# A change to a kernel

A Trainium2 kernel in raw Bass. Each change is traced through the code before it is run; then its result is given, and at the end why.

## The inputs

From the reference program:

~~~python
kernel_name = 'mk_early_fusion_embed_d1_tok_img256_r4_3d9cda'
~~~

The reference program's inputs, by name, type and shape:

~~~text
x: float32 [8, 3, 224, 224]
x_txt: int32 [8, 77]
L0_tok_ln1_g: float32 [192]
L0_tok_ln1_b: float32 [192]
L0_tok_W1: float32 [192, 64]
L0_tok_b1: float32 [64]
L0_tok_ln2_g: float32 [64]
L0_tok_ln2_b: float32 [64]
L0_tok_Wp1: float32 [64, 64]
L0_tok_bp1: float32 [64]
L0_tok_lnp_g: float32 [64]
L0_tok_lnp_b: float32 [64]
L0_tok_Wp2: float32 [64, 64]
L0_tok_bp2: float32 [64]
L0_txt_tables: float32 [18, 1025, 64]
L0_attn_ln_gamma: float32 [64]
L0_attn_ln_beta: float32 [64]
L0_attn_W_qkv: float32 [768, 64]
L0_attn_W_gate: float32 [256, 64]
L0_attn_b_gate: float32 [256]
L0_attn_W_final: float32 [64, 256]
L0_attn_b_final: float32 [64]
L0_ffn_attention_mask: float32 [8, 1, 1, 1024]
L0_ffn_wr: float32 [64, 1]
L0_ffn_br: float32 [1]
L0_ffn_w1: float32 [64, 256]
L0_ffn_b1: float32 [256]
L0_ffn_w2: float32 [256, 64]
L0_ffn_b2: float32 [64]
~~~

## The kernel

This version passes the check below. Parts that the changes do not touch are left out, as marked.

~~~python
from contextlib import ExitStack
import numpy as np
import concourse.bass as bass
from concourse import mybir
from concourse.alu_op_type import AluOpType as ALU
F32 = mybir.dt.float32
BF16 = mybir.dt.bfloat16
I32 = mybir.dt.int32
ACT = mybir.ActivationFunctionType
AX = mybir.AxisListType
RMAX = bass.bass_isa.ReduceOp.max
B = 8
C, HW, PS = 3, 224, 8
GR = HW // PS
NI = GR * GR
L = 77
NU = NI + L
SEQ = 3 * NI + L
T = 7
PI, PT = NI // T, L // T
P = PI + PT
QW = GR // T
D = 64
# ... lines 24 to 26 left out
HQ = 4
# ... lines 28 to 30 left out
SIZES = range(3, 21)
NS = len(SIZES)
# ... lines 33 to 35 left out
KP = 96
BANK = 512
W4 = 4 * P
# ... lines 39 to 53 stand in the diff
    "first": body_jobs(True, False),
    "steady": body_jobs(True, True),
    "last": body_jobs(False, True),
    "epilogue": [j for s in sorted(FFN_JOBS) for j in FFN_JOBS[s]],
}
def slots_of(body):
    at = [(n - len(BODIES[body])) % SLOTS for n in range(len(BODIES[body]))]
# ... lines 61 to 77 left out
def build(nc, x, x_txt, p, out):
    ctx = ExitStack()
    with ctx:
        def sb(name, shape, dt=F32):
            return ctx.enter_context(nc.sbuf_tensor(name, shape, dt))
        def sem(name):
            return ctx.enter_context(nc.semaphore(name))
# ... lines 85 to 88 left out
        before = sb("before", [128, P])
# ... lines 90 to 130 left out
        x2 = sb("x2", [P, T, D])
        x2T = sb("x2T", [KP, NI])
        y2 = x2
# ... lines 134 to 138 left out
        uT = sb("uT", [KP, NU])
        nT = sb("nT", [KP, NU])
        qparts = sb("qparts", [128, 3, NU], BF16)
        kparts = sb("kparts", [128, 3, NU], BF16)
        rest = {k: sb(f"rest_{k}", [128, NU]) for k in "qk"}
        qs = [sb(f"qs{g}", [128, HQ, 2, NU], BF16) for g in range(2)]
        ks = [sb(f"ks{g}", [128, HQ, 2, NU], BF16) for g in range(2)]
        v = [sb(f"v{g}", [P, T, HQ * DH]) for g in range(2)]
        gate = [sb(f"gate{g}", [128, NU]) for g in range(2)]
        e_flat = sb("e_flat", [128, 2 * HQ * NU])
# ... lines 149 to 154 left out
        negmax = sb("negmax", [P, 2, HQ])
        s_all = sb("s_all", [P, 2, HQ])
        s_txt = sb("s_txt", [P, 2, HQ])
        den = sb("den", [P, 2, HQ])
        rden = sb("rden", [P, 2, HQ])
# ... lines 160 to 163 left out
        wT = sb("wT", [KP, NU])
# ... lines 165 to 192 left out
        ids_now_ready = sem("ids_now_ready")
        rows_in = sem("rows_in")
        text_ready = sem("text_ready")
# ... lines 196 to 201 stand in the diff
        silu_ready = sem("silu_ready")
        u_ready = sem("u_ready")
        n_ready = sem("n_ready")
        hub_ready = sem("hub_ready")
        q_top_ready = sem("q_top_ready")
        k_top_ready = sem("k_top_ready")
        q_mid_ready = sem("q_mid_ready")
        k_mid_ready = sem("k_mid_ready")
        q_parts_ready = sem("q_parts_ready")
        k_parts_ready = sem("k_parts_ready")
        q_placed = sem("q_placed")
        k_placed = sem("k_placed")
        negmax_ready = sem("negmax_ready")
# ... lines 215 to 221 left out
        gelu_ready = sem("gelu_ready")
# ... lines 223 to 228 left out
        def wait(eng, s, value):
            if not (isinstance(value, int) and value <= 0):
                eng.wait_ge(s, value)
        def settle(eng):
            eng.sem_inc(settled)
        class Job:
# ... lines 235 to 240 left out
            def wait_filled(self, eng):
                eng.wait_ge(filled[self.k], self.n + 1)
            def wait_drained(self, eng):
                eng.wait_ge(drained[self.k], self.n + 1)
            def fill(self, ins):
                ins.then_inc(filled[self.k], 1)
            def drain(self, ins):
                ins.then_inc(drained[self.k], 1)
# ... lines 249 to 254 left out
            def sync(self):
                if self.n:
                    self.eng.wait_ge(self.sem, self.n)
# ... lines 258 to 269 left out
        def pieces(n):
            return [(a, min(n, a + BANK)) for a in range(0, n, BANK)]
# ... lines 272 to 279 left out
        def _(sp):
# ... lines 281 to 318 left out
            sp.wait_ge(consts_ready, 1)
# ... lines 320 to 322 left out
            load_w(col[0:D, 7:8], p["L0_ffn_wr"], True)
            load_w(col[D:D + 1, 7:8], one(p["L0_ffn_br"]), True)
# ... lines 325 to 342 stand in the diff
                    load(h_all[PI:P, b, t, :], text[t:L:T, :], text_placed)
            def store(b):
                for c in range(3):
                    sp.wait_ge(out_ready, 3 * b + c + 1)
                    n = P if c == 2 else PI
                    load(out[b, c * NI:c * NI + n * T, :].rearrange("(p t) d -> p t d", t=T), o_c[c][0:n, :, :], stored)
            def prologue():
                sp.wait_ge(patches_normed, 1)
# ... lines 351 to 353 left out
            def iteration(body, b, nxt, prev):
                place_quad(b, 1, 2 * b + 1)
                if nxt:
                    sp.wait_ge(patches_normed, b + 2)
# ... lines 358 to 368 left out
        def _(pool):
# ... lines 370 to 391 left out
            step(pool.affine_select(out=images[:, :], in_=images[:, :], compare_op=ALU.is_gt, fill=0.0,
                                     base=PI, pattern=[[0, P]], channel_multiplier=-1))
            step(pool.affine_select(out=v_weight[:, :], in_=v_weight[:, :], compare_op=ALU.is_gt, fill=0.5,
# ... lines 395 to 404 stand in the diff
                        in_offset=bass.IndirectOffsetOnAxis(ap=ids_now[:, n:n + 1], axis=0)).then_inc(rows_in, 16)
            def finish_rstd(k, b, parts):
# ... lines 407 to 412 left out
            def make_hub(b):
# ... lines 414 to 416 left out
                pool.tensor_tensor(h_all[:, b, :, :], h_all[:, b, :, :],
                                   bf_rep[0:P, :].unsqueeze(1).to_broadcast([P, T, D]), ALU.add).then_inc(hub_ready, 1)
            def low_part(parts, k, mid_ready, parts_ready, turn):
                pool.wait_ge(mid_ready, turn + 1)
                pool.tensor_tensor(parts[:, 2, :], rest[k][:, :], parts[:, 1, :], ALU.subtract).then_inc(parts_ready, 1)
            def low_parts(turn):
                low_part(qparts, "q", q_mid_ready, q_parts_ready, turn)
                low_part(kparts, "k", k_mid_ready, k_parts_ready, turn)
            def make_base(b):
                pool.wait_ge(w_ready, b + 1)
                wait(pool, out_ready, 3 * b)
                pool.tensor_tensor(base[:, :, :], h2[:, :, :], w[:, :, :], ALU.add).then_inc(base_ready, 1)
# ... lines 429 to 439 left out
            def finish(body, c, b):
                pool.wait_ge(take_ready, b + 1)
                Job(body, "C5", c).wait_drained(pool)
                wait(pool, stored, 48 * b)
                for k in range(3):
                    if k:
                        pool.wait_ge(out_ready, 3 * b + k)
                    else:
                        wait(pool, out_ready, 3 * b)
                    chain(pool.tensor_tensor(o_c[k][:, :, :], ys[:, :, :],
                                             take[:, k, :].unsqueeze(2).to_broadcast([P, T, D]), ALU.mult))
                    chain.sync()
# ... lines 452 to 458 stand in the diff
                finish_rstd("n", 0, P)
                make_hub(0)
# ... lines 461 to 479 stand in the diff
                    finish_rstd("u", b + 1, P)
                    finish_rstd("n", b + 1, P)
                if prev:
# ... lines 483 to 498 left out
        def _(act):
            chain = Chain(act, "act_chain")
            def copy(dst, src, **kw):
                return act.activation(dst, src, ACT.Copy, **kw)
            def evict(body, name, b, dst, rows_, parts):
                j = Job(body, name, b)
                j.wait_filled(act)
                j.drain(fold(copy, dst, j.tile, rows_, parts))
            def prepare_weights():
# ... lines 508 to 535 left out
                j.drain(copy(wqkv[D:D + 1, INNER:3 * INNER], j.tile[0:1, INNER:3 * INNER]))
                j = Job("prologue", "W7", 0)
                j.wait_filled(act)
                j.drain(copy(ids[:, :, :], j.tile[0:L, 0:NS * B].rearrange("p (n b) -> p n b", n=NS)))
            def evict_patches(body, b):
                for k, name in enumerate(("A1", "A2")):
                    evict(body, name, b, pnT[0:FC, k, :], FC, PI)
            def silu(body, b):
                j = Job(body, "A6", b)
                j.wait_filled(act)
                j.drain(fold(lambda o, i: act.activation(o, i, ACT.Identity, scale=col[0:D, 2:3], bias=col[0:D, 3:4]),
                             zT[:, :], j.tile, D, PI))
                j.wait_drained(act)
                act.activation(x3T[0:D, :], zT[:, :], ACT.Tanh, scale=0.5).then_inc(silu_in_ready, 1)
            def evict_tokens(body, b, dst_b):
# ... lines 551 to 563 stand in the diff
                j.drain(act.activation(v[g][:, :, :], j.tile[0:P, 0:T * HQ * DH].rearrange("p (t n) -> p t n", t=T),
                                       ACT.Copy, scale=v_weight[0:P, :]))
            def gates(body, b, g):
# ... lines 567 to 578 stand in the diff
                act.wait_ge((q_parts_ready, k_parts_ready)[g], turn)
                j.drain(copy(hz[g][:, :], j.tile[:, 0:NU]))
            def gelu_tanh(b, g):
                act.wait_ge(gelu_arg_ready, 2 * b + g + 1)
                act.activation(hT[g][:, :], hT[g][:, :], ACT.Tanh, scale=0.7978845608028654).then_inc(gelu_tanh_ready, 1)
            def evict_route(body, c, b):
                j = Job(body, "C2", c)
                j.wait_filled(act)
                wait(act, cand_ready, b)
                j.drain(copy(route[:, :], j.tile[0:P, 0:NU]))
# ... lines 589 to 595 stand in the diff
                evict("prologue", "A9", 0, nT[0:D, :], D, P)
                top_parts("prologue", 0, 0, 0)
                evict_values("prologue", 0, 0)
                gates("prologue", 0, 0)
# ... lines 600 to 640 stand in the diff
                evict_route(body, b, b)
                gelu_z(body, b, 0, 2 * b + 2)
                gelu_z(body, b, 1, 2 * b + 2)
                gelu_tanh(b, 0)
# ... lines 645 to 647 left out
        def _(dve):
            chain = Chain(dve, "dve_chain")
            def stats(k, b, src, parts):
# ... lines 651 to 658 left out
            def normalize(k, b, dst, src, parts):
# ... lines 660 to 667 left out
            def patch_stats(b):
                dve.wait_ge(patches_in, 16 * QW * C * (b + 1))
                stats("p", b, patch_tile, PI)
# ... lines 671 to 685 stand in the diff
                                         op0=ALU.add, op1=ALU.mult).then_inc(silu_ready, 1)
            def pick_ids(b):
                wait(dve, rows_in, 16 * NS * b)
                dve.tensor_copy(ids_now[:, :], ids[:, :, b]).then_inc(ids_now_ready, 1)
            def sum_text(b):
                dve.wait_ge(rows_in, 16 * NS * (b + 1))
                wait(dve, text_placed, 16 * T * b)
                chain(dve.tensor_reduce(out=text[:, :], in_=rows[:, :, :].rearrange("p n d -> p d n"), axis=AX.X, op=ALU.add))
                chain.sync()
                dve.tensor_scalar(text[:, :], text[:, :], 1.0 / (NS + 1), None, ALU.mult).then_inc(text_ready, 1)
            def u_stats(body, c, b):
                Job(body, "A7", c).wait_drained(dve)
                dve.wait_ge(text_placed, 16 * T * (b + 1))
                stats("u", b, lambda t: h_all[:, b, t, :], P)
            def u_norm(b):
                wait(dve, hub_ready, b)
                normalize("u", b, lambda t: u[:, t, :], lambda t: h_all[:, b, t, :], P).then_inc(u_ready, 1)
            def n_stats(b):
                dve.wait_ge(u_ready, b + 1)
# ... lines 705 to 736 stand in the diff
            def gate_output(b, g):
                dve.wait_ge(av_done, b * STEPS + T * (g + 1))
                dve.scalar_tensor_tensor(out=og[g][:, :], in0=gate[g][:, :], scalar=1.0, in1=o_acc[:, 0:NU],
                                         op0=ALU.add, op1=ALU.mult).then_inc(o_drained, 1)
            def add_residual(body, c, b):
# ... lines 742 to 744 left out
                wait(dve, base_ready, b)
                j.drain(dve.tensor_tensor(h2[:, :, :], j.tile[0:P, 0:T * D].rearrange("p (t d) -> p t d", t=T),
                                          h_all[:, b, :, :], ALU.add))
            def w_stats(body, c, b):
                Job(body, "F", c).wait_drained(dve)
                stats("w", b, lambda t: h2[:, t, :], P)
            def w_norm(b):
                normalize("w", b, lambda t: w[:, t, :], lambda t: h2[:, t, :], P).then_inc(w_ready, 1)
            def own_route(body, c):
# ... lines 754 to 757 left out
            def count_above(tiles):
                for t in tiles:
                    chain.sync()
                    chain(dve.tensor_scalar(cmp[:, :], route[:, :], w_tok[:, t:t + 1], 0.0, ALU.is_gt, ALU.add,
                                            accum_out=cnt_all[:, t:t + 1]))
                    chain.sync()
                    chain(dve.tensor_reduce(out=cnt_txt[:, t:t + 1],
                                            in_=cmp[:, :].rearrange("p (t q) -> p t q", t=T)[:, :, PI:P],
                                            axis=AX.XY, op=ALU.add))
            def candidates(b):
# ... lines 768 to 777 left out
            def tied_tokens(b):
# ... lines 779 to 783 left out
            def selection(body, c, b):
# ... lines 785 to 805 left out
            def gelu_product(b, g):
                dve.wait_ge(gelu_tanh_ready, 2 * b + g + 1)
                dve.scalar_tensor_tensor(out=hT[g][:, :], in0=hT[g][:, :], scalar=1.0, in1=hz[g][:, :],
                                         op0=ALU.add, op1=ALU.mult).then_inc(gelu_ready, 1)
# ... lines 810 to 815 left out
            def hash_text():
# ... lines 817 to 832 left out
                for k in range(2, SIZES[-1] + 1):
                    now, last = k % 2, (k + 1) % 2
# ... lines 835 to 852 left out
            def bias_rows():
# ... lines 854 to 856 left out
                j.drain(dve.tensor_tensor(w1[FC:FC + 1, 1, :], j.tile[0:1, 0:D], row[0:1, 0:D], ALU.add))
                j = Job("prologue", "W6", 0)
                j.wait_filled(dve)
                j.drain(dve.tensor_tensor(wp1[D:D + 1, :], j.tile[0:1, 0:D], row[0:1, D:2 * D], ALU.add))
            def prologue():
                patch_stats(0)
                hash_text()
                patch_norm(0)
# ... lines 865 to 950 stand in the diff
                w_norm(b)
                own_route(body, b)
                count_above(range(T))
                candidates(b)
# ... lines 955 to 961 left out
        def _(pe):
            def job(body, name, c):
                j = Job(body, name, c)
                j.wait_free(pe)
                return j
# ... lines 967 to 1015 left out
            def patch_transposes(body, c, b):
                pe.wait_ge(patches_normed, b + 1)
                for k, name in enumerate(("A1", "A2")):
                    transposes(job(body, name, c), lambda t: pn[:, t, k * FC:(k + 1) * FC], PI, FC)
# ... lines 1020 to 1040 stand in the diff
                if g == 0:
                    Job(body, "A9", c).wait_drained(pe)
                for i, name in enumerate("qk"):
                    a = i * INNER + g * 128
                    project(job(body, f"{name}{g}", c), 128, wqkv[:, a:a + 128], nT)
            def values_gates(body, c, g):
                j = job(body, f"v{g}", c)
                a = 2 * INNER + g * 128
                for t in range(T):
                    ins = pe.matmul(j.tile[0:P, t * 128:(t + 1) * 128], nT[:, t * P:(t + 1) * P], wqkv[:, a:a + 128],
# ... lines 1051 to 1069 stand in the diff
                if t == 0:
                    wait(pe, o_drained, 2 * b + s // T)
                for a, z in pieces(NU):
                    for h in range(HQ):
# ... lines 1074 to 1077 left out
            def output_projection(body, c, b):
                pe.wait_ge(o_drained, 2 * (b + 1))
                token_major(job(body, "F", c), P, [(og[g][:, :], wfinal[:, g, :]) for g in range(2)])
            def w_transposes(body, c, b):
                pe.wait_ge(w_ready, b + 1)
                transposes(job(body, "C1", c), lambda t: w[:, t, :], P, D)
            def routing(body, c):
                Job(body, "C1", c).wait_drained(pe)
                project(job(body, "C2", c), P, wroute[:, :], wT)
            def hidden(body, c, g):
                project(job(body, f"C{3 + g}", c), 128, wh[:, g * 128:(g + 1) * 128], wT)
            def route_transposes(body, c):
                Job(body, "C2", c).wait_drained(pe)
# ... lines 1091 to 1095 left out
            def ffn_out(body, c, b):
                pe.wait_ge(gelu_ready, 2 * (b + 1))
                token_major(job(body, "C5", c), P, [(hT[g][:, :], wy[:, g, :]) for g in range(2)])
            def count_ties(body, c, b):
                pe.wait_ge(tied_ready, b + 1)
                j = job(body, "C6", c)
                pe.matmul(j.tile[0:P, 0:1], before[0:P, :], tied_sum[:, :], start=True, stop=True)
                j.fill(pe.matmul(j.tile[0:P, 1:2], images[0:P, :], tied_sum[:, :], start=True, stop=True))
            def prologue():
# ... lines 1105 to 1159 stand in the diff
                        attend(b - 1, STEPS - 1)
            def epilogue(body, b):
                attend(b, STEPS - 1)
# ... lines 1163 to 1190 left out
~~~

## The check

Each version is built for the chip and then run in the instruction-level simulator with its race detector on. The run must end, and the outputs must be finite and agree with the reference within bounds. A version can fail by a data race, a semaphore race, a deadlock, NaN or inf, wrong values, a read of memory that it has not written, or a refusal by the build. The simulator fills memory that was never written with NaN and refuses most reads of bytes that still belong to an earlier tile. The race detector takes semaphore waits and drains, with what follows from them, as order. Queue order serves between TensorE's matmuls and transposes, except in the row-tile case below; on another engine it does not order a compute instruction's write after an earlier compute instruction's read, whatever the distance. It also counts as data races, when nothing orders them, two engines on one PSUM bank and 32-partition quadrant, reads included; two matmuls from different row tiles of one tiling mode into one bank and quadrant; and two Pool instructions in which different Q7 cores both read or both write the same 16 partitions, the cores being counted from each operand's start partition. A wait on an engine's compute instruction covers its earlier compute instructions. Most reads of SBUF or PSUM bytes last written under another tensor's name are refused, padding included.

## Change 1, to the kernel above

~~~diff
--- before.py
+++ after.py
@@ -39,15 +39,18 @@
 SLOTS = 3
 STEPS = 2 * T
 PARTS = [((0, 0), (0, 2)), ((0, 1), (1, 2)), ((1, 0), (2, 0)), ((1, 1), (2, 1))]
-PATCH_JOBS = {2: ["A1", "A2"], 3: ["A3"], 4: ["A4"], 5: ["A5"], 6: ["A6"], 7: ["A7"], 9: ["A8", "A9"],
-              10: ["q0", "k0"], 11: ["v0", "g0"]}
-OWN_JOBS = {0: ["q1", "k1"], 2: ["v1", "g1"]}
-FFN_JOBS = {2: ["F"], 4: ["C1"], 5: ["C2"], 6: ["C3", "C2b"], 7: ["C4"], 10: ["C5"], 11: ["C6"]}
+PATCH_JOBS = {(1, 1): ["A1", "A2"], (2, 0): ["A3"], (3, 3): ["A4"], (4, 2): ["A5"], (6, 1): ["A6"], (7, 2): ["A7"],
+              (9, 2): ["A8"], (10, 1): ["A9"], (11, 0): ["q0", "k0"], (11, 3): ["v0", "g0"]}
+OWN_JOBS = {(0, 1): ["q1", "k1"], (3, 0): ["v1", "g1"]}
+FFN_JOBS = {(1, 3): ["F"], (4, 0): ["C1"], (5, 0): ["C2"], (5, 1): ["C3"], (6, 0): ["C2b"], (7, 0): ["C4"],
+            (10, 2): ["C5"], (11, 1): ["C6"]}
 def body_jobs(nxt, prev):
     names = []
     for s in range(STEPS):
-        names += [f"s{s}.{h}" for h in range(HQ)]
-        names += (FFN_JOBS.get(s, []) if prev else []) + OWN_JOBS.get(s, []) + (PATCH_JOBS.get(s, []) if nxt else [])
+        for h in range(HQ):
+            at = (s, h)
+            names += [f"s{s}.{h}"]
+            names += (FFN_JOBS.get(at, []) if prev else []) + OWN_JOBS.get(at, []) + (PATCH_JOBS.get(at, []) if nxt else [])
     return names
 BODIES = {
     "prologue": ["W1", "W2", "W3", "W4", "W5", "W6", "W7"] + [j for s in sorted(PATCH_JOBS) for j in PATCH_JOBS[s]],
@@ -196,6 +199,8 @@
         text_placed = sem("text_placed")
         patches_in = sem("patches_in")
         patches_normed = sem("patches_normed")
+        x_normed = sem("x_normed")
+        y_normed = sem("y_normed")
         var_ready = {k: sem(f"var_ready_{k}") for k in mv}
         rstd_ready = {k: sem(f"rstd_ready_{k}") for k in mv}
         silu_in_ready = sem("silu_in_ready")
@@ -325,18 +330,22 @@
             load_w(wh[0:D, :], p["L0_ffn_w1"])
             load_w(wh[D:D + 1, :], one(p["L0_ffn_b1"]))
             assert count[0] == NW + 7
-            def place(parts, dst, side, s):
+            def place(parts, dst, side, blocks, s):
                 for h in range(HQ):
-                    for r, passes in enumerate(PARTS):
-                        i, j = passes[0][side], passes[1][side]
+                    for r in blocks:
+                        i, j = PARTS[r][0][side], PARTS[r][1][side]
                         src = parts[DH * h:DH * h + DH, i:j + 1:max(j - i, 1), :] if j > i else \
                             parts[DH * h:DH * h + DH, i:i + 1, :].to_broadcast([DH, 2, NU])
                         load(dst[DH * r:DH * r + DH, h, :, :], src, s)
             def place_quad(b, g, turn):
+                sp.wait_ge(q_mid_ready, turn + 1)
+                place(qparts, qs[g], 0, (0, 1), q_placed)
+                sp.wait_ge(k_mid_ready, turn + 1)
+                place(kparts, ks[g], 1, (2, 3), k_placed)
                 sp.wait_ge(q_parts_ready, turn + 1)
-                place(qparts, qs[g], 0, q_placed)
+                place(qparts, qs[g], 0, (2, 3), q_placed)
                 sp.wait_ge(k_parts_ready, turn + 1)
-                place(kparts, ks[g], 1, k_placed)
+                place(kparts, ks[g], 1, (0, 1), k_placed)
             def place_text(b):
                 sp.wait_ge(text_ready, b + 1)
                 for t in range(T):
@@ -395,10 +404,10 @@
                                      base=PI, pattern=[[0, 1]], channel_multiplier=-1))
             pool.memset(ys[:, :, :], 0.0).then_inc(consts_ready, 1)
             pool.wait_ge(consts_ready, 1)
-            def gather(b):
+            def gather(b, sizes):
                 pool.wait_ge(ids_now_ready, b + 1)
                 settle(pool)
-                for n in range(NS):
+                for n in sizes:
                     pool.indirect_dma_start(
                         out=rows[:, n, :], out_offset=None,
                         in_=p["L0_txt_tables"].rearrange("n r d -> (n r) d"),
@@ -452,7 +461,7 @@
                     pool.tensor_tensor(o_c[k][:, :, :], o_c[k][:, :, :], base[:, :, :], ALU.add).then_inc(out_ready, 1)
             def prologue():
                 finish_rstd("p", 0, PI)
-                gather(0)
+                gather(0, range(NS))
                 finish_rstd("x", 0, PI)
                 finish_rstd("y", 0, PI)
                 finish_rstd("u", 0, P)
@@ -461,19 +470,19 @@
                 low_parts(0)
             def iteration(body, b, nxt, prev):
                 chain.restart()
-                low_parts(2 * b + 1)
                 if nxt:
-                    gather(b + 1)
                     finish_rstd("p", b + 1, PI)
+                    gather(b + 1, range(0, NS // 2))
                 if prev:
                     finish_rstd("w", b - 1, P)
                 if nxt:
                     finish_rstd("x", b + 1, PI)
-                if prev:
-                    make_base(b - 1)
+                    gather(b + 1, range(NS // 2, NS))
+                low_parts(2 * b + 1)
                 if nxt:
                     finish_rstd("y", b + 1, PI)
                 if prev:
+                    make_base(b - 1)
                     gelu_arg(body, b, 0)
                     gelu_arg(body, b, 1)
                 if nxt:
@@ -551,13 +560,21 @@
                 j = Job(body, "A7", b)
                 j.wait_filled(act)
                 j.drain(copy(h_all[0:PI, dst_b, :, :], j.tile[0:PI, 0:T * D].rearrange("p (t d) -> p t d", t=T)))
+            def evict_embedded(body, name, b):
+                j = Job(body, name, b)
+                j.wait_filled(act)
+                j.drain(copy(x2[0:PI, :, :], j.tile[0:PI, 0:T * D].rearrange("p (t d) -> p t d", t=T)))
             def top_parts(body, b, g, turn):
-                for name, parts, placed, ready in ((f"q{g}", qparts, q_placed, q_top_ready),
-                                                   (f"k{g}", kparts, k_placed, k_top_ready)):
-                    j = Job(body, name, b)
+                jobs = [Job(body, f"{k}{g}", b) for k in "qk"]
+                for k, j, placed in zip("qk", jobs, (q_placed, k_placed)):
                     j.wait_filled(act)
                     wait(act, placed, 16 * HQ * len(PARTS) * turn)
-                    copy(parts[:, 0, :], j.tile[:, 0:NU]).then_inc(ready, 1)
+                    if g == 0:
+                        wait(act, gelu_ready, 2 * b)
+                    j.drain(copy(rest[k][:, :], j.tile[:, 0:NU]))
+                for k, j, parts, ready in zip("qk", jobs, (qparts, kparts), (q_top_ready, k_top_ready)):
+                    j.wait_drained(act)
+                    copy(parts[:, 0, :], rest[k][:, :]).then_inc(ready, 1)
             def evict_values(body, b, g):
                 j = Job(body, f"v{g}", b)
                 j.wait_filled(act)
@@ -567,12 +584,11 @@
                 j = Job(body, f"g{g}", b)
                 j.wait_filled(act)
                 j.drain(act.activation(gate[g][:, :], j.tile[:, 0:NU], ACT.Tanh, scale=0.5))
-            def exps(body, b, s):
-                for h in range(HQ):
-                    j = Job(body, f"s{s}.{h}", b)
-                    act.wait_ge(negmax_ready, (b * STEPS + s) * HQ + h + 1)
-                    j.drain(act.activation(e[:, s % 2, h, :, :], j.tile[0:P, 0:NU].rearrange("p (t q) -> p t q", t=T),
-                                           ACT.Exp, bias=negmax[:, s % 2, h:h + 1], accum_out=s_all[:, s % 2, h:h + 1]))
+            def exp_scores(body, b, s, h):
+                j = Job(body, f"s{s}.{h}", b)
+                act.wait_ge(negmax_ready, (b * STEPS + s) * HQ + h + 1)
+                j.drain(act.activation(e[:, s % 2, h, :, :], j.tile[0:P, 0:NU].rearrange("p (t q) -> p t q", t=T),
+                                       ACT.Exp, bias=negmax[:, s % 2, h:h + 1], accum_out=s_all[:, s % 2, h:h + 1]))
             def gelu_z(body, c, g, turn):
                 j = Job(body, f"C{3 + g}", c)
                 j.wait_filled(act)
@@ -589,7 +605,9 @@
             def prologue():
                 prepare_weights()
                 evict_patches("prologue", 0)
+                evict_embedded("prologue", "A3", 0)
                 evict("prologue", "A4", 0, x2T[0:D, :], D, PI)
+                evict_embedded("prologue", "A5", 0)
                 silu("prologue", 0)
                 evict_tokens("prologue", 0, 0)
                 evict("prologue", "A8", 0, uT[0:D, :], D, P)
@@ -600,41 +618,49 @@
             def iteration(body, b, nxt, prev):
                 chain.restart()
                 for s in range(STEPS):
-                    exps(body, b, s)
-                    if s == 0:
-                        top_parts(body, b, 1, 2 * b + 1)
-                    if s == 2:
-                        evict_values(body, b, 1)
-                        gates(body, b, 1)
-                    if prev:
-                        if s == 4:
-                            evict(body, "C1", b, wT[0:D, :], D, P)
-                        if s == 5:
-                            evict_route(body, b, b - 1)
-                        if s == 6:
-                            gelu_z(body, b, 0, 2 * b + 2)
-                        if s == 7:
-                            gelu_z(body, b, 1, 2 * b + 2)
-                        if s == 8:
-                            gelu_tanh(b - 1, 0)
-                            gelu_tanh(b - 1, 1)
-                    if nxt:
-                        if s == 2:
-                            evict_patches(body, b)
-                        if s == 4:
-                            evict(body, "A4", b, x2T[0:D, :], D, PI)
-                        if s == 6:
-                            silu(body, b)
-                        if s == 7:
-                            evict_tokens(body, b, b + 1)
-                        if s == 9:
-                            evict(body, "A8", b, uT[0:D, :], D, P)
-                            evict(body, "A9", b, nT[0:D, :], D, P)
-                        if s == 10:
-                            top_parts(body, b, 0, 2 * b + 2)
-                        if s == 11:
-                            evict_values(body, b, 0)
-                            gates(body, b, 0)
+                    for h in range(HQ):
+                        at = (s, h)
+                        exp_scores(body, b, s, h)
+                        if at == (0, 1):
+                            top_parts(body, b, 1, 2 * b + 1)
+                        if at == (3, 0):
+                            evict_values(body, b, 1)
+                            gates(body, b, 1)
+                        if prev:
+                            if at == (4, 0):
+                                evict(body, "C1", b, wT[0:D, :], D, P)
+                            if at == (5, 0):
+                                evict_route(body, b, b - 1)
+                            if at == (5, 1):
+                                gelu_z(body, b, 0, 2 * b + 2)
+                            if at == (7, 0):
+                                gelu_z(body, b, 1, 2 * b + 2)
+                            if at == (8, 2):
+                                gelu_tanh(b - 1, 0)
+                            if at == (8, 3):
+                                gelu_tanh(b - 1, 1)
+                        if nxt:
+                            if at == (1, 1):
+                                evict_patches(body, b)
+                            if at == (2, 0):
+                                evict_embedded(body, "A3", b)
+                            if at == (3, 3):
+                                evict(body, "A4", b, x2T[0:D, :], D, PI)
+                            if at == (4, 2):
+                                evict_embedded(body, "A5", b)
+                            if at == (6, 1):
+                                silu(body, b)
+                            if at == (7, 2):
+                                evict_tokens(body, b, b + 1)
+                            if at == (9, 2):
+                                evict(body, "A8", b, uT[0:D, :], D, P)
+                            if at == (10, 1):
+                                evict(body, "A9", b, nT[0:D, :], D, P)
+                            if at == (11, 0):
+                                top_parts(body, b, 0, 2 * b + 2)
+                            if at == (11, 3):
+                                evict_values(body, b, 0)
+                                gates(body, b, 0)
                 chain.restart()
             def epilogue(body, b):
                 evict(body, "C1", b, wT[0:D, :], D, P)
@@ -671,15 +697,11 @@
             def patch_norm(b):
                 normalize("p", b, lambda t: pn[:, t, :].rearrange("p (f x) -> p f x", x=PS), patch_tile, PI)\
                     .then_inc(patches_normed, 1)
-            def psum_tile(j, parts):
-                return lambda t: j.tile[0:parts, D * t:D * t + D]
-            def slot_stats(body, name, c, k, b):
-                j = Job(body, name, c)
-                j.wait_filled(dve)
-                stats(k, b, psum_tile(j, PI), PI)
-            def slot_norm(body, name, c, k, b, dst):
-                j = Job(body, name, c)
-                j.drain(normalize(k, b, lambda t: dst[0:PI, t, :], psum_tile(j, PI), PI))
+            def embedded_stats(body, name, c, k, b):
+                Job(body, name, c).wait_drained(dve)
+                stats(k, b, lambda t: x2[0:PI, t, :], PI)
+            def embedded_norm(k, b, normed):
+                normalize(k, b, lambda t: x2[0:PI, t, :], lambda t: x2[0:PI, t, :], PI).then_inc(normed, 1)
             def silu_product(b):
                 dve.wait_ge(silu_in_ready, b + 1)
                 dve.scalar_tensor_tensor(out=x3T[0:D, :], in0=x3T[0:D, :], scalar=1.0, in1=zT[:, :],
@@ -705,32 +727,34 @@
                 stats("n", b, lambda t: u[:, t, :], P)
             def n_norm(b):
                 normalize("n", b, lambda t: n2[:, t, :], lambda t: u[:, t, :], P).then_inc(n_ready, 1)
-            def mid_parts(body, c, g, turn):
-                for k, parts, top_ready, mid_ready in (("q", qparts, q_top_ready, q_mid_ready),
-                                                       ("k", kparts, k_top_ready, k_mid_ready)):
-                    j = Job(body, f"{k}{g}", c)
-                    dve.wait_ge(top_ready, turn + 1)
-                    j.drain(dve.tensor_tensor(rest[k][:, :], j.tile[:, 0:NU], parts[:, 0, :], ALU.subtract))
-                    j.wait_drained(dve)
-                    dve.tensor_copy(parts[:, 1, :], rest[k][:, :]).then_inc(mid_ready, 1)
-            def maxima(body, b, s):
-                for h in range(HQ):
-                    j = Job(body, f"s{s}.{h}", b)
-                    j.wait_filled(dve)
-                    dve.tensor_reduce(out=negmax[:, s % 2, h:h + 1], in_=j.tile[0:P, 0:NU], axis=AX.X, op=ALU.max,
-                                      negate=True).then_inc(negmax_ready, 1)
-            def scale_values(body, b, s):
-                g, t, r = s // T, s % T, s % 2
+            def mid_parts(k, turn):
+                parts, top_ready, mid_ready = {"q": (qparts, q_top_ready, q_mid_ready),
+                                               "k": (kparts, k_top_ready, k_mid_ready)}[k]
+                dve.wait_ge(top_ready, turn + 1)
+                chain(dve.tensor_tensor(rest[k][:, :], rest[k][:, :], parts[:, 0, :], ALU.subtract))
+                chain.sync()
+                dve.tensor_copy(parts[:, 1, :], rest[k][:, :]).then_inc(mid_ready, 1)
+            def maximum(body, b, s, h):
+                j = Job(body, f"s{s}.{h}", b)
+                j.wait_filled(dve)
+                dve.tensor_reduce(out=negmax[:, s % 2, h:h + 1], in_=j.tile[0:P, 0:NU], axis=AX.X, op=ALU.max,
+                                  negate=True).then_inc(negmax_ready, 1)
+            def text_sums(body, b, s):
                 if s == STEPS - 1:
                     dve.wait_ge(drained[SLOTS - 1], uses_before(body, SLOTS - 1, b))
                 else:
                     Job(body, f"s{s}.{HQ - 1}", b).wait_drained(dve)
-                chain(dve.tensor_reduce(out=s_txt[:, r, :], in_=e[:, r, :, :, PI:P], axis=AX.XY, op=ALU.add))
+                chain(dve.tensor_reduce(out=s_txt[:, s % 2, :], in_=e[:, s % 2, :, :, PI:P], axis=AX.XY, op=ALU.add))
+            def denominators(s):
+                r = s % 2
                 chain.sync()
                 chain(dve.scalar_tensor_tensor(out=den[:, r, :], in0=s_all[:, r, :], scalar=1.5, in1=s_txt[:, r, :],
                                                op0=ALU.mult, op1=ALU.subtract))
-                chain.sync()
-                chain(dve.reciprocal(rden[:, r, :], den[:, r, :]))
+            def reciprocals(s):
+                chain.sync()
+                chain(dve.reciprocal(rden[:, s % 2, :], den[:, s % 2, :]))
+            def scale_values(s):
+                g, t, r = s // T, s % T, s % 2
                 chain.sync()
                 dve.tensor_tensor(vs[:, r, :, :], v[g][:, t, :].rearrange("p (h d) -> p h d", h=HQ),
                                   rden[:, r, :].unsqueeze(2).to_broadcast([P, HQ, DH]), ALU.mult).then_inc(vs_ready, 1)
@@ -865,86 +889,102 @@
                 bias_rows()
                 Job("prologue", "W7", 0).wait_drained(dve)
                 pick_ids(0)
-                slot_stats("prologue", "A3", 0, "x", 0)
-                slot_norm("prologue", "A3", 0, "x", 0, x2)
-                slot_stats("prologue", "A5", 0, "y", 0)
-                slot_norm("prologue", "A5", 0, "y", 0, y2)
+                embedded_stats("prologue", "A3", 0, "x", 0)
+                embedded_norm("x", 0, x_normed)
+                embedded_stats("prologue", "A5", 0, "y", 0)
+                embedded_norm("y", 0, y_normed)
                 silu_product(0)
                 sum_text(0)
                 u_stats("prologue", 0, 0)
                 u_norm(0)
                 n_stats(0)
                 n_norm(0)
-                mid_parts("prologue", 0, 0, 0)
+                mid_parts("q", 0)
+                mid_parts("k", 0)
             def iteration(body, b, nxt, prev):
                 chain.restart()
                 for s in range(STEPS):
-                    if nxt:
-                        if s == 1:
-                            patch_stats(b + 1)
-                        if s == 4:
-                            slot_norm(body, "A3", b, "x", b + 1, x2)
-                        if s == 6:
-                            slot_norm(body, "A5", b, "y", b + 1, y2)
-                        if s == 7:
-                            silu_product(b + 1)
-                        if s == 8:
-                            u_stats(body, b, b + 1)
-                        if s == 9:
-                            n_norm(b + 1)
-                    maxima(body, b, s)
-                    if s:
-                        scale_values(body, b, s - 1)
-                    elif prev:
-                        scale_values(body, b, STEPS - 1)
-                    if s == 0:
-                        mid_parts(body, b, 1, 2 * b + 1)
+                    last = s - 1 if s else STEPS - 1 if prev else None
+                    for h in range(HQ):
+                        at = (s, h)
+                        maximum(body, b, s, h)
+                        if last is not None:
+                            if h == 0:
+                                text_sums(body, b, last)
+                            if h == 1:
+                                denominators(last)
                         if nxt:
-                            pick_ids(b + 1)
-                    if s == 1:
+                            if at == (0, 0):
+                                patch_stats(b + 1)
+                            if at == (0, 3):
+                                patch_norm(b + 1)
+                                pick_ids(b + 1)
+                            if at == (2, 2):
+                                embedded_stats(body, "A3", b, "x", b + 1)
+                            if at == (3, 0):
+                                embedded_norm("x", b + 1, x_normed)
+                            if at == (5, 0):
+                                embedded_stats(body, "A5", b, "y", b + 1)
+                            if at == (5, 2):
+                                embedded_norm("y", b + 1, y_normed)
+                            if at == (5, 3):
+                                sum_text(b + 1)
+                            if at == (7, 0):
+                                silu_product(b + 1)
+                            if at == (8, 1):
+                                u_stats(body, b, b + 1)
+                            if at == (8, 3):
+                                u_norm(b + 1)
+                            if at == (9, 0):
+                                n_stats(b + 1)
+                            if at == (9, 2):
+                                n_norm(b + 1)
+                            if at == (11, 2):
+                                mid_parts("q", 2 * b + 2)
+                            if at == (11, 3):
+                                mid_parts("k", 2 * b + 2)
+                        if at == (1, 1):
+                            mid_parts("q", 2 * b + 1)
+                        if at == (1, 2):
+                            mid_parts("k", 2 * b + 1)
+                        if at == (8, 0):
+                            gate_output(b, 0)
                         if prev:
-                            gate_output(b - 1, 1)
-                        if nxt:
-                            patch_norm(b + 1)
-                    if s == 7:
-                        gate_output(b, 0)
-                    if prev:
-                        if s == 2:
-                            add_residual(body, b, b - 1)
-                            w_stats(body, b, b - 1)
-                        if s == 3:
-                            w_norm(b - 1)
-                        if s == 6:
-                            own_route(body, b)
-                            count_above(range(0, 2))
-                        if s == 7:
-                            count_above(range(2, 5))
-                        if s == 8:
-                            count_above(range(5, 7))
-                            candidates(b - 1)
-                        if s == 9:
-                            gelu_product(b - 1, 0)
-                            gelu_product(b - 1, 1)
-                        if s == 10:
-                            tied_tokens(b - 1)
-                            ffn_output(body, b, b - 1)
-                        if s == 11:
-                            selection(body, b, b - 1)
-                    if nxt:
-                        if s == 3:
-                            slot_stats(body, "A3", b, "x", b + 1)
-                        if s == 4:
-                            sum_text(b + 1)
-                        if s == 5:
-                            slot_stats(body, "A5", b, "y", b + 1)
-                        if s == 8:
-                            u_norm(b + 1)
-                            n_stats(b + 1)
-                        if s == 10:
-                            mid_parts(body, b, 0, 2 * b + 2)
+                            if at == (1, 0):
+                                gate_output(b - 1, 1)
+                            if at == (1, 3):
+                                add_residual(body, b, b - 1)
+                            if at == (2, 1):
+                                w_stats(body, b, b - 1)
+                            if at == (3, 1):
+                                w_norm(b - 1)
+                            if at == (6, 0):
+                                own_route(body, b)
+                            if (6, 1) <= at <= (7, 3):
+                                count_above(range(4 * s + h - 25, 4 * s + h - 24))
+                            if at == (8, 2):
+                                candidates(b - 1)
+                            if at == (9, 1):
+                                gelu_product(b - 1, 0)
+                            if at == (9, 3):
+                                gelu_product(b - 1, 1)
+                            if at == (10, 1):
+                                tied_tokens(b - 1)
+                            if at == (10, 2):
+                                ffn_output(body, b, b - 1)
+                            if at == (11, 1):
+                                selection(body, b, b - 1)
+                        if last is not None:
+                            if h == 1:
+                                reciprocals(last)
+                            if h == 2:
+                                scale_values(last)
                 chain.restart()
             def epilogue(body, b):
-                scale_values(body, b, STEPS - 1)
+                text_sums(body, b, STEPS - 1)
+                denominators(STEPS - 1)
+                reciprocals(STEPS - 1)
+                scale_values(STEPS - 1)
                 gate_output(b, 1)
                 add_residual(body, b, b)
                 w_stats(body, b, b)
@@ -1020,21 +1060,22 @@
             def embed(body, c):
                 Job(body, "A2", c).wait_drained(pe)
                 token_major(job(body, "A3", c), PI, [(pnT[0:FC, 0, :], w1[0:FC, 0, :]), (pnT[:, 1, :], w1[:, 1, :])])
-            def x2_transposes(body, c):
-                Job(body, "A3", c).wait_drained(pe)
+            def x2_transposes(body, c, b):
+                pe.wait_ge(x_normed, b + 1)
                 transposes(job(body, "A4", c), lambda t: x2[0:PI, t, :], PI, D)
             def pool_in(body, c):
                 Job(body, "A4", c).wait_drained(pe)
                 token_major(job(body, "A5", c), PI, [(x2T[:, :], wp1[:, :])])
-            def y2_transposes(body, c):
-                Job(body, "A5", c).wait_drained(pe)
+            def y2_transposes(body, c, b):
+                pe.wait_ge(y_normed, b + 1)
                 transposes(job(body, "A6", c), lambda t: y2[0:PI, t, :], PI, D)
             def pool_out(body, c, b):
                 pe.wait_ge(silu_ready, b + 1)
                 token_major(job(body, "A7", c), PI, [(x3T[:, :], wp2[:, :])])
-            def token_transposes(body, c, b):
+            def u_transposes(body, c, b):
                 pe.wait_ge(u_ready, b + 1)
                 transposes(job(body, "A8", c), lambda t: u[:, t, :], P, D)
+            def n_transposes(body, c, b):
                 pe.wait_ge(n_ready, b + 1)
                 transposes(job(body, "A9", c), lambda t: n2[:, t, :], P, D)
             def queries_keys(body, c, g):
@@ -1051,19 +1092,18 @@
                                     start=True, stop=True)
                 j.fill(ins)
                 project(job(body, f"g{g}", c), 128, wgate[:, g * 128:(g + 1) * 128], uT)
-            def scores(body, b, s):
+            def scores(body, b, s, h):
                 g, t = s // T, s % T
-                if t == 0:
+                if t == 0 and h == 0:
                     turn = 2 * b + g + 1
                     pe.wait_ge(q_placed, 16 * HQ * len(PARTS) * turn)
                     pe.wait_ge(k_placed, 16 * HQ * len(PARTS) * turn)
-                for h in range(HQ):
-                    j = job(body, f"s{s}.{h}", b)
-                    for r in range(2):
-                        for a, z in pieces(NU):
-                            ins = pe.matmul(j.tile[0:P, a:z], qs[g][:, h, r, t * P:(t + 1) * P], ks[g][:, h, r, a:z],
-                                            start=(r == 0), stop=(r == 1))
-                    j.fill(ins)
+                j = job(body, f"s{s}.{h}", b)
+                for r in range(2):
+                    for a, z in pieces(NU):
+                        ins = pe.matmul(j.tile[0:P, a:z], qs[g][:, h, r, t * P:(t + 1) * P], ks[g][:, h, r, a:z],
+                                        start=(r == 0), stop=(r == 1))
+                j.fill(ins)
             def attend(b, s):
                 t, r = s % T, s % 2
                 pe.wait_ge(vs_ready, b * STEPS + s + 1)
@@ -1105,55 +1145,61 @@
                 weight_jobs()
                 patch_transposes("prologue", 0, 0)
                 embed("prologue", 0)
-                x2_transposes("prologue", 0)
+                x2_transposes("prologue", 0, 0)
                 pool_in("prologue", 0)
-                y2_transposes("prologue", 0)
+                y2_transposes("prologue", 0, 0)
                 pool_out("prologue", 0, 0)
-                token_transposes("prologue", 0, 0)
+                u_transposes("prologue", 0, 0)
+                n_transposes("prologue", 0, 0)
                 queries_keys("prologue", 0, 0)
                 values_gates("prologue", 0, 0)
             def iteration(body, b, nxt, prev):
                 for s in range(STEPS):
-                    scores(body, b, s)
-                    if s == 0:
-                        queries_keys(body, b, 1)
-                    if s == 2:
+                    for h in range(HQ):
+                        at = (s, h)
+                        scores(body, b, s, h)
                         if prev:
-                            output_projection(body, b, b - 1)
-                        values_gates(body, b, 1)
-                    if prev:
-                        if s == 4:
-                            w_transposes(body, b, b - 1)
-                        if s == 5:
-                            routing(body, b)
-                        if s == 6:
-                            hidden(body, b, 0)
-                            route_transposes(body, b)
-                        if s == 7:
-                            hidden(body, b, 1)
-                        if s == 10:
-                            ffn_out(body, b, b - 1)
-                        if s == 11:
-                            count_ties(body, b, b - 1)
-                    if nxt:
-                        if s == 2:
-                            patch_transposes(body, b, b + 1)
-                        if s == 3:
-                            embed(body, b)
-                        if s == 4:
-                            x2_transposes(body, b)
-                        if s == 5:
-                            pool_in(body, b)
-                        if s == 6:
-                            y2_transposes(body, b)
-                        if s == 7:
-                            pool_out(body, b, b + 1)
-                        if s == 9:
-                            token_transposes(body, b, b + 1)
-                        if s == 10:
-                            queries_keys(body, b, 0)
-                        if s == 11:
-                            values_gates(body, b, 0)
+                            if at == (1, 3):
+                                output_projection(body, b, b - 1)
+                            if at == (4, 0):
+                                w_transposes(body, b, b - 1)
+                            if at == (5, 0):
+                                routing(body, b)
+                            if at == (5, 1):
+                                hidden(body, b, 0)
+                            if at == (6, 0):
+                                route_transposes(body, b)
+                            if at == (7, 0):
+                                hidden(body, b, 1)
+                            if at == (10, 2):
+                                ffn_out(body, b, b - 1)
+                            if at == (11, 1):
+                                count_ties(body, b, b - 1)
+                        if at == (0, 1):
+                            queries_keys(body, b, 1)
+                        if at == (3, 0):
+                            values_gates(body, b, 1)
+                        if nxt:
+                            if at == (1, 1):
+                                patch_transposes(body, b, b + 1)
+                            if at == (2, 0):
+                                embed(body, b)
+                            if at == (3, 3):
+                                x2_transposes(body, b, b + 1)
+                            if at == (4, 2):
+                                pool_in(body, b)
+                            if at == (6, 1):
+                                y2_transposes(body, b, b + 1)
+                            if at == (7, 2):
+                                pool_out(body, b, b + 1)
+                            if at == (9, 2):
+                                u_transposes(body, b, b + 1)
+                            if at == (10, 1):
+                                n_transposes(body, b, b + 1)
+                            if at == (11, 0):
+                                queries_keys(body, b, 0)
+                            if at == (11, 3):
+                                values_gates(body, b, 0)
                     if s:
                         attend(b, s - 1)
                     elif prev:
~~~

### Trace

1. Hunks in order.
- Job tables become keyed by (step, head); `body_jobs` emits per head. Touches slot numbering of the three PSUM slots.
- New semaphores `x_normed`, `y_normed`.
- SP: `place` takes `blocks`; `place_quad` starts half the copies on `q_mid_ready`/`k_mid_ready`.
- Pool: `gather` is split in two halves (`rows`, `rows_in`); `low_parts` and `make_base` move later.
- ACT: `evict_embedded` copies A3 and A5 into `x2`; `top_parts` evicts q/k into `rest`; `exps` becomes one head per call; the schedule is per head.
- DVE: `embedded_stats`/`embedded_norm` work in place on `x2`; `mid_parts` works in place on `rest`; `scale_values` splits into four; new schedule.
- PE: new waits for `x_normed`/`y_normed`; A8/A9 split; scores per head; new schedule.

2. Does the job list agree with PE's issue order? The PATCH, OWN and FFN keys are disjoint. PE at (0,1) issues s0.1, q1, k1; at (1,1) s1.1, A1, A2; at (1,3) F; (2,0) A3; (3,0) v1, g1; (3,3) A4; (4,0) C1; (4,2) A5; (5,0) C2; (5,1) C3; (6,0) C2b; (6,1) A6; (7,0) C4; (7,2) A7; (9,2) A8; (10,1) A9; (10,2) C5; (11,0) q0, k0; (11,1) C6; (11,3) v0, g0. The tables give the same. The sorted epilogue stays F, C1, C2, C3, C2b, C4, C5, C6. The last job of a body is still s13.3, at slot 2, so `uses_before(body, SLOTS - 1, b)` in `text_sums` still names it.

3. Are the early placements reading finished parts? On the q side, PARTS gives blocks 0 and 1 the pairs (0,0), (0,1); blocks 2 and 3 need (1,2). On the k side, blocks 2 and 3 need (0,0), (1,1); blocks 0 and 1 need (0,2), (1,2). So blocks (0,1) of q and (2,3) of k use parts 0 and 1 only. Part 1's writer increments `mid_ready`; part 0's writer increments `top_ready`, on which DVE waited. Each turn still places 4 × 4 copies, 256 per semaphore, equal to `16 * HQ * len(PARTS)`.
Can the early copy overwrite `qs[1]` under old scores? `mid_ready` for turn 2b+1 follows the fill of q1 at (0,1), after every score of b-1. For `qs[0]`, q0 at (11,0) follows step 6. Ordered. The Trainium skill's DMA page says only the full increment shows that the data has landed; both readers wait for a whole turn's total.

4. `rest` now has ACT as first writer. Old readers: Pool `low_part` and, since `gelu_z` guards `hz[g]` by `q_parts_ready`/`k_parts_ready`, apparently the GELU buffers (the declaration is left out). Is the overwrite ordered? `wait(act, placed, ... * turn)` covers every copy of the previous turn, including those after `parts_ready`, thus the low-part read. For g == 0, `wait(act, gelu_ready, 2 * b)`: iteration b at (9,1) and (9,3) completes `gelu_product(b-1, ·)`, total 2b. For b = 0 the value is 0 and the wait is skipped; in steady b = 3 it is 6. Then `j.wait_drained(act)` precedes the read into `parts[:, 0, :]`. DVE's in-place subtraction waits `top_ready`, that read's completion; `chain.sync()` precedes the copy to part 1. Pool waits `mid_ready`. Later `gelu_z(b, 0, 2b+2)` needs 2b+2 low parts, turns 0 to 2b+1. Each overwrite has an earlier completion behind it.

5. `x2`, shared by `y2`. ACT writes it after A3 fills; DVE waits A3 drained, reads statistics, then normalises in place. Could DVE's write race its own statistics read? `normalize` must use the `rstd` that Pool's `finish_rstd` forms from `var_ready`; the exact waits are in left-out lines, but that handshake existed for each k. PE waits `x_normed` b+2 with argument b+1: one increment in the prologue and one per earlier iteration, then this one at (3,0). A5 is filled after the x2 transposes, so ACT's second write follows PE's reads. The next A3 follows A6's reads. For A3 and A5, rows 0:PI are written and only 0:PI read. 448 fp32 columns fit one bank.

6. Pool order against deadlock. p needs DVE (0,0); gather half needs (0,3); w needs (2,1); x needs (2,2); second half; `low_parts` needs (1,1), (1,2); y needs (5,0); base needs w at (3,1); `gelu_arg` needs C3, C4 at (5,1), (7,0); u (8,1); n (9,0). Consumers: `patch_norm` (0,3), x norm (3,0), w norm (3,1), y norm (5,2), `sum_text` (5,3), scores step 7, `gelu_tanh` (8,2), `u_norm` (8,3), `n_norm` (9,2). Each follows its producer. 0..8 and 9..17 make 18 gathers, so `rows_in` reaches 16·18·(b+2) for `sum_text(b+1)`. The rewrite of `rows` follows `ids_now_ready`, issued by DVE after the old sum.

7. PE against DVE and ACT. `patches_normed` (0,3) before (1,1); `gate_output(b-1,1)` (1,0) after `attend(b-1,13)` at the end of step 0, before F at (1,3); `gate_output(b,0)` (8,0) after `attend(b,6)` at the end of step 7, and `attend(b,7)` at the end of step 8 needs it. y (5,2) before (6,1); silu ACT (6,1), DVE (7,0), PE (7,2); u (8,3) before (9,2); n (9,2) before (10,1); GELU (9,3) before (10,2); ties (10,1) before (11,1). DVE's A3 statistics (2,2) follow ACT's (2,0), A5's (5,0) follow (4,2). No backward wait is found.

8. The split denominators. `text_sums` at h = 0 waits the last exponential; `denominators` syncs at h = 1, then `reciprocals`, then `scale_values` at h = 2. `rden[r]` is rewritten at (s+1,1) after `scale_values(s-2)` at (s-1,2): PE's `attend(s-2)` waited on `vs_ready` before filling s.0, which DVE waited for. `s_txt` and `den` rewrites lie beyond later chain syncs. `negmax`, `e` and `vs` take the same PE route; at a body boundary `attend(b-1,13)` ends step 0. In the first body `last` is None for step 0.

9. `count_above`: (6,1) gives 24+1-25 = 0, (7,0) gives 3, (7,3) gives 6: seven tiles, each opening with `chain.sync()`. `candidates` at (8,2) follows. `route` at ACT (5,0) reaches DVE through C2 drained, then C2b.

10. `v[1]` and `gate[1]` rewritten at (3,0): DVE's last reads of them at (0,2) and (1,0) precede PE's waits on `vs_ready` and `o_drained`. First reads at (8,2) follow `text_sums` waits on later ACT drains. ACT reads PSUM alone for A3, A5, q and k, so the former shared tiles shed a reader.

11. No fault is met. The riskiest access is ACT's write of `rest` at (11,0) over the GELU operand, closed by `wait(act, gelu_ready, 2 * b)`. Left-out aliases and `normalize` remain as residual doubt. The forecast is a pass.

Verdict before the run: it passes the check (chance of passing: 82 in 100).

### Result

The version passed the check.

## Why change 1 passed

A near version failed with a data race:

~~~text
RaceCondition: Single-core race (core 0)
READ(e_flat) without proper synchronization with prior op WRITE(e_flat) which is Activation instruction #120, but this READ is only synchronized with Activation instructions through #119.
Prior Instruction I-1271 : ACT Activation wait:S[negmax_ready]>=55 out=[dt.float32@e_flat_set+5166:[[6888, 123], [1, 861]], dt.float32@s_all_set+6:[[8, 123], [1, 1]]] in=[dt.float32@slot1_set:[[1024, 123], [1, 861]], dt.float32@negmax_set+6:[[8, 123], [1, 1]], 1, 0] func=ActivationFunctionType.Exp  update:S[slot1_drained]++1
[cut]
~~~

From that version to this one:

~~~diff
--- before.py
+++ after.py
@@ -905,13 +905,13 @@
                 chain.restart()
                 for s in range(STEPS):
-                    last = (b, s - 1) if s else (b - 1, STEPS - 1) if prev else None
+                    last = s - 1 if s else STEPS - 1 if prev else None
                     for h in range(HQ):
                         at = (s, h)
                         maximum(body, b, s, h)
-                        if last:
+                        if last is not None:
                             if h == 0:
-                                text_sums(body, *last)
+                                text_sums(body, b, last)
                             if h == 1:
-                                denominators(last[1])
+                                denominators(last)
                         if nxt:
                             if at == (0, 0):
@@ -975,9 +975,9 @@
                             if at == (11, 1):
                                 selection(body, b, b - 1)
-                        if last:
+                        if last is not None:
                             if h == 1:
-                                reciprocals(last[1])
+                                reciprocals(last)
                             if h == 2:
-                                scale_values(last[1])
+                                scale_values(last)
                 chain.restart()
             def epilogue(body, b):
~~~

The change could most easily have broken where step 0 of a body finishes the previous body's step 13. `text_sums` reads `e` there, and `e`'s last writers are ACT's exponentials of the body before. The line that orders it is `dve.wait_ge(drained[SLOTS - 1], uses_before(body, SLOTS - 1, b))`. It must be given the current body's index: uses of slot 2 before body b include s13.3 of body b-1. The version calls `text_sums(body, b, last)`; the replaced kernel also called `scale_values(body, b, STEPS - 1)`.

The near version passed `(b - 1, STEPS - 1)`, so the count fell one body short. Its message fits: `negmax_ready` >= 55 is body 0, step 13, head 2 (13·4+2+1), and `e_flat` offset 5166 = (4+2)·861. The read was ordered only through Activation #119, likely s13.1, whose drain freed slot 0 for the s0.0 that `maximum` awaits. The reading instruction is not named; likely it is the `tensor_reduce` into `s_txt`.

The rule is the check's, with the code: a wait on an engine's compute instruction covers its earlier compute instructions, so waiting for s13.3 covers s13.2. `is not None` also matters, since `last` is 0 at step 1. The body of `uses_before` is left out; the message supports its meaning. On a chip: not run.

The trace in hindsight. Step 2 decided it in part: it placed s13.3 in slot 2 and named the `uses_before` wait. Step 8 said `text_sums` "waits the last exponential" without testing which body index the call passes, the very point on which the near version failed. Step 10 is false in one half: "First reads at (8,2)" holds for `v[1]`, but `gate[1]` is first read by `gate_output(b - 1, 1)` at (1,0) of the next body, or in the epilogue; the order still holds. Steps 4, 5 and 9 rested on left-out lines: the `hz` alias, the waits in `normalize`, and the C2b path to `own_route`. The pass settles those doubts for the simulator alone.

To carry over. When a software-pipelined loop finishes the previous body's last step in the next body, check which body index each wait count receives, and that the count includes the previous body's last producer.
